# A change to a kernel

A Trainium2 kernel in raw Bass. Each change is traced through the code before it is run; then its result is given, and at the end why.

## The inputs

From the reference program:

~~~python
kernel_name = 'mk_vit_tower_cls_d1_tok_img256_59db6a'
~~~

The reference program's inputs, by name, type and shape:

~~~text
x: float32 [16, 3, 384, 384]
cls_tok: float32 [1, 1, 256]
L0_tok_conv_w: float32 [256, 3, 16, 16]
L0_tok_conv_b: float32 [256]
L0_tok_ln_w: float32 [256]
L0_tok_ln_b: float32 [256]
L0_tok_qkv_w: float32 [768, 256]
L0_tok_qkv_b: float32 [768]
L0_tok_proj_w: float32 [256, 256]
L0_tok_proj_b: float32 [256]
L0_tok_ff_w1: float32 [1024, 256]
L0_tok_ff_b1: float32 [1024]
L0_tok_ff_w2: float32 [256, 1024]
L0_tok_ff_b2: float32 [256]
L0_attn_W0: float32 [512, 256]
L0_attn_b0: float32 [512]
L0_attn_W1: float32 [512, 256]
L0_attn_b1: float32 [512]
L0_ffn_router_w1: float32 [256, 128]
L0_ffn_router_b1: float32 [128]
L0_ffn_router_w2: float32 [128, 6]
L0_ffn_router_b2: float32 [6]
L0_ffn_expert_w1: float32 [6, 256, 256]
L0_ffn_expert_b1: float32 [6, 256]
L0_ffn_expert_w2: float32 [6, 256, 256]
L0_ffn_expert_b2: float32 [6, 256]
L0_ffn_expert_w3: float32 [6, 256, 256]
L0_ffn_expert_b3: float32 [6, 256]
~~~

## The kernel

This version passes the check below. Parts that the changes do not touch are left out, as marked.

~~~python
from contextlib import ExitStack
import numpy as np
import concourse.bass as bass
from concourse import mybir
ALU = mybir.AluOpType
ACT = mybir.ActivationFunctionType
AX_X = mybir.AxisListType.X
F32 = mybir.dt.float32
F16 = mybir.dt.float16
U32 = mybir.dt.uint32
P = 128
IMAGES, CHANNELS, SIDE, PATCH = 16, 3, 384, 16
D = 256
M = D // P
PATCHES = (SIDE // PATCH) ** 2
TOKENS = IMAGES * PATCHES
SEQ = PATCHES + 1
KP = CHANNELS * PATCH * PATCH // P
HF = 1024
MH = HF // P
HEADS, WINDOW = 8, 64
HD = D // HEADS
EXPERTS = 6
ROUTER = D // 2
N = 384
CH = 2
STEPS = TOKENS // (N * CH)
PAIRS = N // (2 * WINDOW)
WINDOWS = N // WINDOW
VALUES = 2
VROWS = WINDOWS // VALUES * 4
POSITIONS = 3
assert (N * POSITIONS) % PATCHES == 0
HALF = [SEQ - SEQ // 2, SEQ // 2]
START = [0, HALF[0]]
TILES = 3
TILE = [HALF[0] // TILES + 1, HALF[1] // TILES]
TSTEP = HALF[1] // TILES
WS = 64.0
INV = 1.0 / WS
EPS = 1e-5
def _columns(sizes):
    at, out = 0, {}
    for name, size in sizes:
        out[name] = at
        at += size
    return out, at
WA, WA_COLS = _columns([("conv", KP * D), ("ff1", M * HF), ("ff2", MH * D), ("qkv", M * 3 * D), ("proj", M * D)])
WB, WB_COLS = _columns([("gru0", M * 2 * D), ("gru1", M * 2 * D), ("router1", M * ROUTER),
                        ("expert1", EXPERTS * M * D), ("expert2", EXPERTS * M * D), ("expert3", EXPERTS * M * D)])
BC, BC_COLS = _columns([("conv", M), ("ln_w", M), ("ln_b", M), ("ff1", MH), ("ff2", M), ("qkv", 3 * M), ("proj", M),
                        ("gru0", 2 * M), ("gru1", 2 * M), ("router1", 1), ("expert1", EXPERTS * M),
                        ("expert2", EXPERTS * M), ("router2", EXPERTS), ("router2_w", EXPERTS), ("cls", M)])
WA_PARTS = [(0, KP * D), (WA["ff1"], M * HF), (WA["ff2"], MH * D), (WA["qkv"], M * 3 * D), (WA["proj"], M * D)]
WB_PART = WB_COLS // 15
GROUPS = {"patches": 1, "conv": M, "mean": 1, "var": 1, "up0": MH, "up1": MH, "down0": M, "down1": M,
          "query_key": 2 * M, "value": VALUES, "score": PAIRS, "turn": PAIRS, "mix": PAIRS, "proj": M}
def entry(stage, c, lo=0, hi=None, ahead=0):
    return stage, c, lo, GROUPS[stage] if hi is None else hi, ahead
TOKENIZER = [
    entry("up0", 1, 0, 2), entry("down0", 0), entry("up0", 1, 2, 4), entry("query_key", 0), entry("up0", 1, 4, 6),
    entry("value", 0), entry("score", 0), entry("up0", 1, 6, 8), entry("down0", 1, 0, 1), entry("turn", 0),
    entry("down0", 1, 1, 2), entry("mix", 0), entry("patches", 0, ahead=1),
    entry("query_key", 1), entry("value", 1), entry("proj", 0), entry("score", 1), entry("up1", 0, 0, 4),
    entry("turn", 1), entry("up1", 0, 4, 8), entry("mix", 1), entry("down1", 0), entry("proj", 1),
    entry("patches", 1, ahead=1),
    entry("conv", 0, ahead=1), entry("mean", 0, ahead=1), entry("up1", 1, 0, 3), entry("var", 0, ahead=1),
    entry("up1", 1, 3, 8),
    entry("up0", 0, 0, 2, 1), entry("down1", 1), entry("up0", 0, 2, 5, 1),
    entry("conv", 1, ahead=1), entry("mean", 1, ahead=1), entry("up0", 0, 5, 7, 1), entry("var", 1, ahead=1),
    entry("up0", 0, 7, 8, 1),
]
GROUPS.update({"mean1": 1, "var1": 1, "gru0": 2 * M, "gru1": 2 * M, "mixed": 0, "mean2": 1, "var2": 1, "router1": 1,
               "router2": 1, "weights": 1, "share": EXPERTS})
LAG2, LAG3 = 1, 3
def expert_steps():
    for n in range(EXPERTS + LAG3):
        if n < EXPERTS:
            yield 1, n
        if 0 <= n - LAG2 < EXPERTS:
            yield 2, n - LAG2
        if 0 <= n - LAG3 < EXPERTS:
            yield 3, n - LAG3
# ... lines 84 to 96 left out
LAYER = layer_phase(0, 0) + layer_phase(1, 1)
def parts_of(body):
    return {"first": [e for e in body if e[4]], "body": body, "last": [e for e in body if not e[4]]}
def rotate(body, places, repeats, start=None, has=lambda stage, n: True):
    filled = dict(start or {p: 0 for p in places})
    plans = {}
# ... lines 103 to 107 left out
    for part, seq in sequences.items():
# ... lines 109 to 112 left out
            if k >= len(places):
                before = seq[k - len(places)]
            elif part == "first":
                before = None
            else:
                before = ends[p][:3] + (ends[p][3] - 1,)
            plan[s, c, n] = (p, filled[p] + k // len(places), uses[p] if part == "body" else 0, before)
        plans[part] = plan
        for p in places:
            filled[p] += uses[p] * (repeats - 1 if part == "body" else 1)
    return plans, filled
TOKENIZER_SIGNALS = {
    "raw_hi": 1, "raw_lo": 1, "conv_out": M, "mean_out": 1, "squared": 1, "var_out": 1, "inverse": 1, "normed": 1,
    "affine": M, "residual": 1, "x0_hi": 1, "x0_lo": 1, "up0_out": MH, "up0_hi": MH, "up0_lo": MH, "down0_out": M,
    "down0_hi": M, "down0_lo": M, "query_key_out": 2 * M, "q_hi": M, "q_lo": M, "k_lo": M, "v_hi": VALUES,
    "value_out": VALUES, "score_top": PAIRS, "score_out": PAIRS, "prob_exp": PAIRS, "prob_sum": PAIRS,
    "prob_rec": PAIRS, "prob_out": PAIRS, "turn_hi": PAIRS, "turn_out": PAIRS, "mix_out": PAIRS, "mix_hi": PAIRS,
    "mix_lo": PAIRS, "proj_out": M, "attended": M, "x1_hi": M, "x1_lo": M, "up1_out": MH, "up1_hi": MH,
    "up1_lo": MH, "down1_out": M, "tokens_out": M,
}
FULL_USERS = {"query_key": "k_lo", "up0": "up0_lo", "up1": "up1_lo", "down0": "down0_lo", "mix": "mix_lo",
              "proj": "attended", "down1": "tokens_out"}
RING = 2
def full_signal(stage, n):
    if stage == "query_key":
        return ("q_lo", n) if n < M else ("k_lo", n - M)
    return FULL_USERS[stage], n
ROUTE_STEPS = 19
LAYER_SIGNALS = {
# ... lines 142 to 151 left out
def build_program(nc, patches, pos, wa, wb, cols, b3, ident, out, images=IMAGES):
    steps = images * PATCHES // (N * CH)
    tok = nc.dram_tensor("tokens_dram", (P, M, TOKENS), F32, kind="Internal").ap()
    with ExitStack() as whole:
        def sb(ctx, name, shape, dt=F32):
            return ctx.enter_context(nc.sbuf_tensor(name, shape, dt))
        def sem(name):
            return whole.enter_context(nc.semaphore(name))
# ... lines 160 to 163 left out
        col = sb(whole, "col", [P, BC_COLS])
        ncol = sb(whole, "ncol", [P, BC_COLS])
        epsc = sb(whole, "epsc", [P, 1])
        scale = sb(whole, "scale", [P, 1])
        ones = sb(whole, "ones", [P, P])
# ... lines 169 to 175 left out
        bank = [whole.enter_context(nc.psum_tensor("bank%d" % b, [P, 512], F32)) for b in range(8)]
        consts_loaded, consts_made = sem("consts_loaded"), sem("consts_made")
        wa_loaded = [sem("wa_loaded%d" % n) for n in range(len(WA_PARTS))]
# ... lines 179 to 184 left out
        S = {n: sem(n) for n in TOKENIZER_SIGNALS}
        half_loaded = [sem("half_loaded%d" % c) for c in range(CH)]
        out_stored = [sem("out_stored%d" % c) for c in range(CH)]
        L = {n: sem(n) for n in LAYER_SIGNALS}
        def count(signals, name, t, n=0):
            return signals[name] * (t + CH) + n + 1
        def weight(block, base, k, width, a, b):
            return block[:, base + k * width + a:base + k * width + b]
        def bias(table, name, m, a=0, b=P):
            return table[a:b, BC[name] + m:BC[name] + m + 1]
        def product(pe, o, terms):
            for k, ((wh, wl), (xh, xl)) in enumerate(terms):
                pe.matmul(o, wh, xh, start=(k == 0), stop=False)
                pe.matmul(o, wh, xl, start=False, stop=False)
                mm = pe.matmul(o, wl, xh, start=False, stop=(k == len(terms) - 1))
            return mm
        plan_a, filled = rotate(TOKENIZER, list(range(8)), steps, has=lambda stage, n: stage != "patches")
        plan_b, _ = rotate(LAYER, list(range(6)), images, filled, has=lambda stage, n: stage != "expert3")
        plan_full, full_uses = rotate(TOKENIZER, list(range(RING)), steps, has=lambda stage, n: stage in FULL_USERS)
        def run_parts(eng, repeats, part, settle=None):
            part(-1, "first")
            if settle is not None:
                settle()
            with eng.Fori(0, repeats - 1) as i:
                part(i, "body")
            part(repeats - 1, "last")
        with ExitStack() as ctx:
            raw = sb(ctx, "raw", [P, CH, KP * N])
            table = sb(ctx, "table", [P, CH, M * N])
            pat_h = sb(ctx, "pat_h", [P, CH, KP * N], F16)
            pat_l = sb(ctx, "pat_l", [P, CH, KP * N], F16)
            z = sb(ctx, "z", [P, CH, M, N])
            res = sb(ctx, "res", [P, CH, M, N])
            vexp_h = sb(ctx, "vexp_h", [P, CH, WINDOWS * 4, 2 * HD], F16)
            vexp_l = sb(ctx, "vexp_l", [P, CH, WINDOWS * 4, 2 * HD], F16)
            kexp_h = sb(ctx, "kexp_h", [P, M, WINDOWS, 4, WINDOW], F16)
            kexp_l = sb(ctx, "kexp_l", [P, M, WINDOWS, 4, WINDOW], F16)
            with ExitStack() as first:
                wraw = sb(first, "wraw", [P, 2, M * HF])
                block = first.enter_context(nc.Block())
                @block.sync
                def _(sp):
                    sp.dma_start(wraw[:, 0, 0:WA_PARTS[0][1]], wa[:, 0:WA_PARTS[0][1]]).then_inc(wa_loaded[0], 16)
                    for c in range(CH):
                        sp.dma_start(raw[:, c, :], patches[c]).then_inc(raw_loaded[c], 16)
                        sp.dma_start(table[:, c, :], pos[c]).then_inc(table_loaded[c], 16)
                    for src, dst in ((cols, col[:, :]), (ident, idf[:, :]), (b3, b3raw[:, :])):
                        sp.dma_start(dst, src).then_inc(consts_loaded, 16)
                    for n, (a, size) in enumerate(WA_PARTS):
                        if n == 0:
                            continue
                        if n >= 2:
                            sp.wait_ge(wa_lo, n - 1)
                        sp.dma_start(wraw[:, n % 2, 0:size], wa[:, a:a + size]).then_inc(wa_loaded[n], 16)
                @block.scalar
                def _(act):
                    for n, (a, size) in enumerate(WA_PARTS):
                        act.wait_ge(wa_loaded[n], 16)
                        act.activation(wah[:, a:a + size], wraw[:, n % 2, 0:size], ACT.Copy, scale=WS).then_inc(wa_hi, 1)
                @block.vector
                def _(dve):
                    for name, per in TOKENIZER_SIGNALS.items():
                        dve.sem_inc(S[name], per * CH)
                    for name, per in LAYER_SIGNALS.items():
                        dve.sem_inc(L[name], per * CH)
                    for c in range(CH):
                        dve.sem_inc(tokens_stored[c], 16)
                        dve.sem_inc(out_stored[c], 16)
                    for n, (a, size) in enumerate(WA_PARTS):
                        dve.wait_ge(wa_hi, n + 1)
                        dve.scalar_tensor_tensor(wal[:, a:a + size], wraw[:, n % 2, 0:size], WS, wah[:, a:a + size],
                                                 ALU.mult, ALU.subtract).then_inc(wa_lo, 1)
                @block.gpsimd
                def _(pool):
                    pool.memset(ones[:, :], 1.0 / D).then_inc(consts_made, 1)
                    pool.memset(epsc[:, :], EPS).then_inc(consts_made, 1)
                    pool.memset(scale[:, :], WS).then_inc(consts_made, 1)
                    for t in (kexp_h, kexp_l, vexp_h, vexp_l):
                        pool.memset(t[:], 0.0).then_inc(consts_made, 1)
                    pool.wait_ge(consts_loaded, 48)
                    pool.tensor_scalar(ncol[:, :], col[:, :], -1.0, None, ALU.mult).then_inc(consts_made, 1)
                    pool.tensor_copy(idh[:, :], idf[:, :]).then_inc(consts_made, 1)
                    pool.tensor_copy(sel[:, :], b3raw[:, D:D + EXPERTS * P]).then_inc(consts_made, 1)
                    pool.tensor_scalar(b3raw[:, 0:D], b3raw[:, 0:D], WS, None, ALU.mult).then_inc(consts_made, 1)
                    pool.wait_ge(consts_made, 11)
                    pool.tensor_copy(b3h[:, :], b3raw[:, 0:D]).then_inc(consts_made, 1)
                    pool.wait_ge(consts_made, 12)
                    pool.tensor_tensor(b3l[:, :], b3raw[:, 0:D], b3h[:, :], ALU.subtract).then_inc(consts_made, 1)
            with ExitStack() as second:
                hid_h = sb(second, "hid_h", [P, CH, MH, N], F16)
                hid_l = sb(second, "hid_l", [P, CH, MH, N], F16)
                x_h = sb(second, "x_h", [P, CH, M, N], F16)
                x_l = sb(second, "x_l", [P, CH, M, N], F16)
# ... lines 278 to 287 left out
                def at(name, t, n=0):
                    return count(TOKENIZER_SIGNALS, name, t, n)
                def product_of(eng, i, part, key):
                    b, k, step, _ = plan_a[part][key]
                    eng.wait_ge(bank_full[b], i * step + k + 1)
                    return bank[b]
                @block.sync
                def _(sp):
                    with sp.Fori(0, steps - 1) as i:
                        for c in range(CH):
                            sp.wait_ge(S["raw_lo"], at("raw_lo", CH * i + c))
                            sp.dma_start(raw[:, c, :], patches[bass.ds(CH * i + CH + c, 1)].rearrange("a p n -> (a p) n")
                                         ).then_inc(raw_loaded[c], 16)
                        for c in range(CH):
                            sp.wait_ge(S["residual"], at("residual", CH * i + c))
                            sp.dma_start(table[:, c, :], pos[bass.ds(CH * i + CH + c, 1)].rearrange("a p n -> (a p) n")
                                         ).then_inc(table_loaded[c], 16)
                        for c in range(CH):
                            sp.wait_ge(S["tokens_out"], at("tokens_out", CH * i + c, M - 1))
                            sp.dma_start(tok[:, :, bass.ds((CH * i + c) * N, N)], z[:, c, :, :]).then_inc(tokens_stored[c], 16)
                    for c in range(CH):
                        sp.wait_ge(S["tokens_out"], at("tokens_out", CH * (steps - 1) + c, M - 1))
                        sp.dma_start(tok[:, :, (CH * (steps - 1) + c) * N:(CH * steps - CH + c + 1) * N], z[:, c, :, :]
                                     ).then_inc(tokens_stored[c], 16)
                    for c in range(CH):
                        sp.wait_ge(tokens_stored[c], 16 * steps + 16)
                @block.gpsimd
                def _(pool):
                    with pool.Fori(0, WB_COLS // WB_PART) as n:
                        cut = bass.ds(n * WB_PART, WB_PART)
                        pool.dma_start(wbraw[:, :], wb[:, cut]).then_inc(wb_loaded, 16)
                        pool.wait_ge(wb_loaded, 16 * n + 16)
                        pool.tensor_tensor(wbraw[:, :], wbraw[:, :], scale[:, 0:1].broadcast_to([P, WB_PART]),
                                           ALU.mult).then_inc(wb_scaled, 1)
                        pool.wait_ge(wb_scaled, n + 1)
                        pool.tensor_copy(wbh[:, cut], wbraw[:, :]).then_inc(wb_hi, 1)
                        pool.wait_ge(wb_hi, n + 1)
                        pool.tensor_tensor(wbl[:, cut], wbraw[:, :], wbh[:, cut], ALU.subtract).then_inc(wb_lo, 1)
                        pool.wait_ge(wb_lo, n + 1)
                @block.tensor
                def _(pe):
                    def stages(i, part):
                        def group(key, ready=None):
                            b, _, _, before = plan_a[part][key]
                            s = None if before is None else before[0]
                            if ready is not None:
                                pe.wait_ge(S[ready[0]], at(*ready))
                            if s is not None and (ready is None or ready[0] != s + "_out"):
                                pe.wait_ge(S[s + "_out"], at(s + "_out", CH * (i + before[3]) + before[1], before[2]))
                            return bank[b], bank_full[b]
                        def linear(stage, c, lo, hi, ready, name, ktiles, width, xh, xl):
                            for m in range(lo, hi):
                                o, filled = group((stage, c, m), ready if m == lo else None)
                                product(pe, o[:, 0:N], [
                                    ([weight(w, WA[name], k, width, m * P, m * P + P) for w in (wah, wal)], (xh(k), xl(k)))
                                    for k in range(ktiles)]).then_inc(filled, 1)
                        for stage, c, lo, hi, ahead in parts_of(TOKENIZER)[part]:
                            t = CH * (i + ahead) + c
                            xs = (lambda k, c=c: x_h[:, c, k, :]), (lambda k, c=c: x_l[:, c, k, :])
                            if stage == "conv":
                                linear(stage, c, lo, hi, ("raw_lo", t), "conv", KP, D, lambda k: pat_h[:, c, k * N:(k + 1) * N],
                                       lambda k: pat_l[:, c, k * N:(k + 1) * N])
                            elif stage in ("mean", "var"):
                                src, ready = (z, ("conv_out", t, M - 1)) if stage == "mean" else (res, ("squared", t))
                                o, filled = group((stage, c, 0), ready)
                                for m in range(M):
                                    mm = pe.matmul(o[:, 0:N], ones[:, :], src[:, c, m, :], start=(m == 0), stop=(m == M - 1))
                                mm.then_inc(filled, 1)
                            elif stage in ("up0", "up1"):
                                ready = ("x0_lo", t) if stage == "up0" else ("x1_lo", t, M - 1)
                                linear(stage, c, lo, hi, ready, "ff1", M, HF, *xs)
                            elif stage in ("down0", "down1"):
                                ready = ("up0_lo" if stage == "down0" else "up1_lo", t, MH - 1)
                                linear(stage, c, lo, hi, ready, "ff2", MH, D, lambda k: hid_h[:, c, k, :], lambda k: hid_l[:, c, k, :])
                            elif stage == "query_key":
                                linear(stage, c, lo, hi, ("down0_lo", t, M - 1), "qkv", M, 3 * D, *xs)
                            elif stage == "value":
                                for n in range(lo, hi):
                                    o, filled = group((stage, c, n))
                                    for w in range(WINDOWS // VALUES):
                                        a = (n * (WINDOWS // VALUES) + w) * WINDOW
                                        for r in range(2):
                                            mm = product(pe, o[r * 64:r * 64 + 64, w * P:w * P + P], [
# ... lines 371 to 373 left out
                                                for k in range(M)])
                                    mm.then_inc(filled, 1)
                            elif stage == "score":
                                pe.wait_ge(S["q_lo"], at("q_lo", t, M - 1))
                                pe.wait_ge(S["k_lo"], at("k_lo", t, M - 1))
                                for p in range(lo, hi):
                                    o, filled = group((stage, c, p))
                                    for w in range(2):
                                        a = (2 * p + w) * WINDOW
                                        for f in range(M):
                                            mm = product(pe, o[w * WINDOW:(w + 1) * WINDOW, f * 256:(f + 1) * 256], [
                                                ([x[:, c, f, a:a + WINDOW] for x in (q_h, q_l)],
                                                 [x[:, f, 2 * p + w, :, :].rearrange("p a b -> p (a b)") for x in (kexp_h, kexp_l)])])
                                    mm.then_inc(filled, 1)
                            elif stage == "turn":
                                for p in range(lo, hi):
                                    o, filled = group((stage, c, p), ("prob_out", t, p))
                                    for h in range(4):
                                        mm = pe.transpose(o[:, h * P:(h + 1) * P],
                                                          prob[:, c, p, 2 * h:2 * h + 2, :].rearrange("p a b -> p (a b)"), idf[:, :])
                                    mm.then_inc(filled, 1)
                            elif stage == "mix":
                                for p in range(lo, hi):
                                    o, filled = group((stage, c, p), ("turn_out", t, p))
                                    for h in range(4):
                                        for w in range(2):
                                            r = (h % 2) * 2 * HD
                                            a = (h // 2) * P + w * WINDOW
                                            mm = product(pe, o[r:r + 2 * HD, a:a + WINDOW], [
                                                ([x[:, c, (2 * p + w) * 4 + h, :] for x in (vexp_h, vexp_l)],
                                                 [x[:, p, h, w * WINDOW:(w + 1) * WINDOW] for x in (pt_h, pt_l)])])
                                    mm.then_inc(filled, 1)
                            elif stage == "proj":
                                linear(stage, c, lo, hi, ("mix_lo", t, PAIRS - 1), "proj", M, D, *xs)
                    def settle():
                        pe.wait_ge(S["up0_out"], at("up0_out", 0, MH - 1))
                        pe.wait_ge(S["var_out"], at("var_out", 1))
                    run_parts(pe, steps, stages, settle)
                @block.scalar
                def _(act):
                    act.wait_ge(consts_made, 13)
                    def stages(i, part):
                        def keep(key):
                            r, _, _, before = plan_full[part][key]
                            if before is not None:
                                name, n = full_signal(before[0], before[2])
                                act.wait_ge(S[name], at(name, CH * (i + before[3]) + before[1], n))
                            return full[:, r, :]
                        for stage, c, lo, hi, ahead in parts_of(TOKENIZER)[part]:
                            t = CH * (i + ahead) + c
                            if stage == "conv":
                                act.wait_ge(tokens_stored[c], 16 * (i + ahead) + 16)
                                for m in range(lo, hi):
                                    o = product_of(act, i, part, (stage, c, m))
                                    act.activation(z[:, c, m, :], o[:, 0:N], ACT.Identity, bias=bias(col, "conv", m),
                                                   scale=INV).then_inc(S["conv_out"], 1)
                            elif stage == "patches":
                                act.wait_ge(raw_loaded[c], 16 * (i + ahead) + 16)
                                act.activation(pat_h[:, c, :], raw[:, c, :], ACT.Copy).then_inc(S["raw_hi"], 1)
                            elif stage == "mean":
                                act.wait_ge(S["mean_out"], at("mean_out", t))
                                act.activation(res[:, c, :, :], z[:, c, :, :], ACT.Square).then_inc(S["squared"], 1)
                            elif stage == "var":
                                o = product_of(act, i, part, (stage, c, 0))
                                act.activation(std[:, c, :], o[:, 0:N], ACT.Sqrt, bias=epsc[:, 0:1]).then_inc(S["var_out"], 1)
                                act.wait_ge(S["normed"], at("normed", t))
                                for m in range(M):
                                    act.activation(res[:, c, m, :], z[:, c, m, :], ACT.Identity, bias=bias(col, "ln_b", m),
                                                   scale=bias(col, "ln_w", m)).then_inc(S["affine"], 1)
                            elif stage in ("up0", "up1"):
                                for m in range(lo, hi):
                                    f = keep((stage, c, m))
                                    o = product_of(act, i, part, (stage, c, m))
                                    act.activation(f, o[:, 0:N], ACT.Gelu_apprx_tanh, bias=bias(col, "ff1", m),
# ... lines 448 to 484 left out
                            elif stage == "mix":
                                for p in range(lo, hi):
# ... lines 487 to 491 left out
                                    a.then_inc(S["mix_out"], 1)
                    run_parts(act, steps, stages, lambda: act.wait_ge(S["up0_lo"], at("up0_lo", 0, MH - 1)))
                @block.vector
                def _(dve):
                    def stages(i, part):
                        def kept(key):
                            return full[:, plan_full[part][key][0], :]
                        def split(src, hi, lo, hi_name, lo_name, t, n=0):
                            dve.tensor_copy(hi, src).then_inc(S[hi_name], 1)
                            dve.wait_ge(S[hi_name], at(hi_name, t, n))
                            dve.tensor_tensor(lo, src, hi, ALU.subtract).then_inc(S[lo_name], 1)
                        for stage, c, lo, hi, ahead in parts_of(TOKENIZER)[part]:
                            t = CH * (i + ahead) + c
                            zc, rc = (x[:, c, :, :] for x in (z, res))
                            if stage == "patches":
                                dve.wait_ge(S["raw_hi"], at("raw_hi", t))
                                dve.tensor_tensor(pat_l[:, c, :], raw[:, c, :], pat_h[:, c, :], ALU.subtract).then_inc(S["raw_lo"], 1)
                            elif stage == "mean":
                                o = product_of(dve, i, part, (stage, c, 0))
                                dve.tensor_tensor(zc, zc, o[:, 0:N].unsqueeze(1).broadcast_to([P, M, N]),
                                                  ALU.subtract).then_inc(S["mean_out"], 1)
                            elif stage == "var":
                                dve.wait_ge(S["var_out"], at("var_out", t))
                                dve.reciprocal(std[:, c, :], std[:, c, :]).then_inc(S["inverse"], 1)
                                dve.wait_ge(S["inverse"], at("inverse", t))
                                dve.tensor_tensor(zc, zc, std[:, c, :].unsqueeze(1).broadcast_to([P, M, N]),
                                                  ALU.mult).then_inc(S["normed"], 1)
                                dve.wait_ge(S["affine"], at("affine", t, M - 1))
                                dve.wait_ge(table_loaded[c], 16 * (i + ahead) + 16)
                                dve.tensor_tensor(rc.rearrange("p m n -> p (m n)"), rc.rearrange("p m n -> p (m n)"),
                                                  table[:, c, :], ALU.add).then_inc(S["residual"], 1)
                                dve.wait_ge(S["residual"], at("residual", t))
                                split(rc, x_h[:, c, :, :], x_l[:, c, :, :], "x0_hi", "x0_lo", t)
# ... lines 525 to 555 left out
                            elif stage == "score":
                                for p in range(lo, hi):
                                    o = product_of(dve, i, part, (stage, c, p)).rearrange("p (h k) -> p h k", h=HEADS)
                                    dve.tensor_reduce(top[:, c, p, :], o, AX_X, ALU.max).then_inc(S["score_top"], 1)
                                    dve.wait_ge(S["score_top"], at("score_top", t, p))
                                    dve.tensor_tensor(prob[:, c, p, :, :], o, top[:, c, p, :].unsqueeze(2).broadcast_to([P, HEADS, WINDOW]),
                                                      ALU.subtract).then_inc(S["score_out"], 1)
                                for p in range(lo, hi):
                                    pr, rr = prob[:, c, p, :, :], rec[:, c, p, :]
                                    dve.wait_ge(S["prob_exp"], at("prob_exp", t, p))
                                    dve.tensor_reduce(rr, pr, AX_X, ALU.add).then_inc(S["prob_sum"], 1)
                                    dve.wait_ge(S["prob_sum"], at("prob_sum", t, p))
                                    dve.reciprocal(rr, rr).then_inc(S["prob_rec"], 1)
                                    dve.wait_ge(S["prob_rec"], at("prob_rec", t, p))
                                    dve.scalar_tensor_tensor(pr, pr, WS, rr.unsqueeze(2).broadcast_to([P, HEADS, WINDOW]),
                                                             ALU.mult, ALU.mult).then_inc(S["prob_out"], 1)
                            elif stage == "turn":
                                for p in range(lo, hi):
                                    dve.wait_ge(S["turn_hi"], at("turn_hi", t, p))
                                    b = plan_a[part][stage, c, p][0]
                                    hi, lo = (x[:, p, :, :].rearrange("p a b -> p (a b)") for x in (pt_h, pt_l))
                                    dve.tensor_tensor(lo, bank[b][:, :], hi, ALU.subtract).then_inc(S["turn_out"], 1)
                            elif stage == "mix":
                                for p in range(lo, hi):
# ... lines 580 to 582 left out
                            elif stage == "proj":
                                for m in range(lo, hi):
                                    dve.wait_ge(S["proj_out"], at("proj_out", t, m))
                                    dve.tensor_tensor(res[:, c, m, :], kept((stage, c, m)), res[:, c, m, :], ALU.add).then_inc(S["attended"], 1)
                                    dve.wait_ge(S["attended"], at("attended", t, m))
                                    if m == 0:
                                        product_of(dve, i, part, (stage, c, M - 1))
                                    split(res[:, c, m, :], x_h[:, c, m, :], x_l[:, c, m, :], "x1_hi", "x1_lo", t, m)
                            elif stage == "down1":
                                for m in range(lo, hi):
                                    dve.wait_ge(S["down1_out"], at("down1_out", t, m))
                                    dve.tensor_tensor(z[:, c, m, :], kept((stage, c, m)), res[:, c, m, :], ALU.add).then_inc(S["tokens_out"], 1)
                    run_parts(dve, steps, stages)
        with ExitStack() as ctx:
# ... lines 597 to 635 left out
            def at(name, t, n=0):
                return count(LAYER_SIGNALS, name, t, n)
            def product_of(eng, i, part, key):
                b, k, step, _ = plan_b[part][key]
                eng.wait_ge(bank_full[b], i * step + k + 1)
                return bank[b]
            def cut(c):
                return slice(START[c], START[c] + HALF[c])
            @block.sync
            def _(sp):
                first = [1, START[1]]
                size = [HALF[0] - 1, HALF[1]]
                for c in range(CH):
                    a = first[c]
                    sp.dma_start(hin[:, :, a:a + size[c]], tok[:, :, a - 1:a - 1 + size[c]]).then_inc(half_loaded[c], 16)
                def store(i, c):
                    sp.wait_ge(L["combined"], at("combined", CH * i + c, M - 1))
                    sp.dma_start(out[:, :, bass.ds(i * SEQ + START[c], HALF[c])], ob[:, :, cut(c)]).then_inc(out_stored[c], 16)
                def load(i, c):
                    sp.wait_ge(L["mixed"], at("mixed", CH * i + c))
                    a = first[c]
                    sp.dma_start(hin[:, :, a:a + size[c]], tok[:, :, bass.ds((i + 1) * PATCHES + a - 1, size[c])]
                                 ).then_inc(half_loaded[c], 16)
                with sp.Fori(0, images - 1) as i:
                    for c in range(CH):
                        load(i, c)
                    for c in range(CH):
                        store(i, c)
                for c in range(CH):
                    store(images - 1, c)
                for c in range(CH):
                    sp.wait_ge(out_stored[c], 16 * images + 16)
            @block.gpsimd
            def _(pool):
                pool.memset(chance[:], -1.0).then_inc(layer_consts, 1)
                for e in range(EXPERTS):
                    pool.memset(number[:, :, e:e + 1], float(e)).then_inc(layer_consts, 1)
            @block.tensor
            def _(pe):
                pe.wait_ge(layer_consts, 2 + EXPERTS)
                def stages(i, part):
                    def group(key, ready=None):
                        b, _, _, before = plan_b[part][key]
                        s = None if before is None else before[0]
                        if ready is not None:
                            pe.wait_ge(L[ready[0]], at(*ready))
                        if s is not None and (ready is None or ready[0] != s + "_out"):
                            pe.wait_ge(L[s + "_out"], at(s + "_out", CH * (i + before[3]) + before[1], before[2]))
                        return bank[b], bank_full[b]
                    for stage, c, lo, hi, ahead in parts_of(LAYER)[part]:
                        t = CH * (i + ahead) + c
                        w = HALF[c]
                        if stage[:-1] in ("mean", "var"):
                            if stage == "mean1":
                                pe.wait_ge(half_loaded[c], 16 * (i + ahead) + 16)
                                ready = None
                            else:
# ... lines 693 to 695 left out
                            for m in range(M):
                                mm = pe.matmul(o[:, 0:w], ones[:, :], src[:, m, cut(c)], start=(m == 0), stop=(m == M - 1))
                            mm.then_inc(filled, 1)
                        elif stage in ("gru0", "gru1"):
                            name = "norm1_lo" if stage == "gru0" else "state0_lo"
# ... lines 701 to 712 left out
                        elif stage == "router2":
                            o, filled = group(("router2", c, 0), ("router1_out", t))
                            for j in range(TILES):
                                a = START[c] + j * TSTEP
                                mm = pe.matmul(o[0:TILE[c], j * EXPERTS:(j + 1) * EXPERTS], rh[:, a:a + TILE[c]],
                                               col[:, BC["router2_w"]:BC["router2_w"] + EXPERTS], start=True, stop=True)
                            mm.then_inc(filled, 1)
                        elif stage == "weights":
                            o, filled = group(("weights", c, 0), ("route", t, ROUTE_STEPS - 1))
                            for j in range(TILES):
                                a = j * TSTEP
                                mm = pe.transpose(o[0:2 * EXPERTS, :].bitcast(F16)[:, a:a + TILE[c]],
                                                  parts[0:TILE[c], c, j, :], idh[0:TILE[c], 0:TILE[c]])
                            mm.then_inc(filled, 1)
                        elif stage == "share":
                            for e in range(EXPERTS):
                                o, filled = group((stage, c, e), ("weights_out", t) if e == 0 else None)
                                pe.matmul(o[:, 0:w], sel[:, e * P:e * P + P], wt[:, cut(c)], start=True, stop=True).then_inc(filled, 1)
                        elif stage[:-1] == "expert":
                            layer, e = int(stage[-1]), lo // M
# ... lines 733 to 743 left out
                            for m in range(M):
# ... lines 745 to 754 left out
                                if e == EXPERTS - 1:
                                    pe.matmul(sums[m][:, 0:w], b3h[:, m * P:m * P + P], wt[:, cut(c)], start=False, stop=False)
                                    pe.matmul(sums[m][:, 0:w], b3l[:, m * P:m * P + P], wt[:, cut(c)],
                                              start=False, stop=True).then_inc(L["sums_full"], 1)
                def settle():
                    pe.wait_ge(L["share_out"], at("share_out", 0, EXPERTS - 1))
                    pe.wait_ge(L["gru1_out"], at("gru1_out", 1, 2 * M - 1))
                run_parts(pe, images, stages, settle)
            @block.scalar
            def _(act):
                def stages(i, part):
                    for stage, c, lo, hi, ahead in parts_of(LAYER)[part]:
                        t = CH * (i + ahead) + c
                        w = HALF[c]
                        if stage[:-1] == "mean":
                            k = stage[-1]
                            act.wait_ge(L[stage + "_out"], at(stage + "_out", t))
                            act.activation(sq[:, :, cut(c)], z[:, :, cut(c)], ACT.Square).then_inc(L["squared" + k], 1)
                        elif stage[:-1] == "var":
                            o = product_of(act, i, part, (stage, c, 0))
                            act.activation(std[:, cut(c)], o[:, 0:w], ACT.Sqrt, bias=epsc[:, 0:1]).then_inc(L[stage + "_out"], 1)
                        elif stage in ("gru0", "gru1"):
                            for n in range(lo, hi):
                                o, m, f = product_of(act, i, part, (stage, c, n)), n // 2, (n % 2) * M + n // 2
                                if n % 2 == 0:
                                    act.activation(forget[:, m, cut(c)], o[:, 0:w], ACT.Sigmoid, bias=bias(ncol, stage, f), scale=-INV)
                                    act.activation(take[:, m, cut(c)], o[:, 0:w], ACT.Sigmoid, bias=bias(col, stage, f),
                                                   scale=INV).then_inc(L[stage + "_out"], 1)
                                else:
                                    act.activation(soft[:, m, cut(c)], o[:, 0:w], ACT.Sigmoid, bias=bias(col, stage, f), scale=INV)
                                    act.activation(cand[:, m, cut(c)], o[:, 0:w], ACT.Relu, bias=bias(col, stage, f),
                                                   scale=INV).then_inc(L[stage + "_out"], 1)
                        elif stage == "router1":
                            o = product_of(act, i, part, ("router1", c, 0))
                            act.activation(rh[:, cut(c)], o[:, 0:w], ACT.Relu, bias=bias(col, "router1", 0),
                                           scale=INV).then_inc(L["router1_out"], 1)
                        elif stage == "router2":
                            lg = logit[0:TILE[c], c, :, :].rearrange("p a b -> p (a b)")
                            act.wait_ge(L["route"], at("route", t, 1))
                            act.activation(lg, lg, ACT.Exp).then_inc(L["router_exp"], 1)
                            act.wait_ge(L["route"], at("route", t, 8))
                            act.activation(gap[0:TILE[c], c, :], gap[0:TILE[c], c, :], ACT.Exp).then_inc(L["router_exp2"], 1)
                        elif stage == "share":
                            for e in range(EXPERTS):
                                o = product_of(act, i, part, (stage, c, e))
                                act.activation(share[:, e, cut(c)], o[:, 0:w], ACT.Copy).then_inc(L["share_out"], 1)
                        elif stage in ("expert1", "expert2"):
                            used, ring = ("h1_lo", full1) if stage == "expert1" else ("h2_lo", full2)
                            for n in range(lo, hi):
                                act.wait_ge(L[used], at(used, t, n - 2))
                                o = product_of(act, i, part, (stage, c, n))
                                act.activation(ring[:, n % M, 0:w], o[:, 0:w], ACT.Relu, bias=bias(col, stage, n),
                                               scale=INV).then_inc(L[stage + "_out"], 1)
                run_parts(act, images, stages)
            @block.vector
            def _(dve):
                dve.tensor_copy(hin[:, :, 0:1], col[:, BC["cls"]:BC["cls"] + M].unsqueeze(2)).then_inc(layer_consts, 1)
                dve.wait_ge(layer_consts, 2 + EXPERTS)
                def stages(i, part):
                    def split(src, hi, lo, hi_name, lo_name, t, n=0):
                        dve.tensor_copy(hi, src).then_inc(L[hi_name], 1)
                        dve.wait_ge(L[hi_name], at(hi_name, t, n))
                        dve.tensor_tensor(lo, src, hi, ALU.subtract).then_inc(L[lo_name], 1)
                    for stage, c, lo, hi, ahead in parts_of(LAYER)[part]:
                        t = CH * (i + ahead) + c
# ... lines 820 to 862 left out
                            def step(d):
                                d.then_inc(L["route"], 1)
                                dve.wait_ge(L["route"], at("route", t, done[0]))
                                done[0] += 1
                            def wide(x):
                                return x.unsqueeze(2).broadcast_to([q, TILES, EXPERTS])
# ... lines 869 to 929 left out
def _by_input(w):
    k, n = w.shape
    return w.reshape(k // P, P, n).transpose(1, 0, 2).reshape(P, -1)
def _positions():
    place = np.arange(PATCHES, dtype=np.float32)[:, None]
    i = np.arange(0, D, 2, dtype=np.float32)
    angle = place * np.exp(-np.log(np.float32(10000.0)) * i / np.float32(D)).astype(np.float32)
    pe = np.stack([np.sin(angle), np.cos(angle)], axis=-1).reshape(PATCHES, D).astype(np.float32)
    every = np.tile(pe, (IMAGES, 1))
    return np.ascontiguousarray(every.reshape(TOKENS // N, N, M, P).transpose(0, 3, 2, 1).reshape(TOKENS // N, P, M * N))
def kernel(x, cls_tok, **w):
# ... lines 941 to 944 left out
    patches = np.asarray(x).reshape(IMAGES, CHANNELS, side, PATCH, side, PATCH).transpose(1, 3, 5, 0, 2, 4)
    patches = patches.reshape(KP, P, TOKENS // N, N).transpose(2, 1, 0, 3).reshape(TOKENS // N, P, KP * N)
# ... lines 947 to 950 left out
    def tall(v):
        return v.reshape(-1, P).T
    rows = [tall(g["tok_" + n]) for n in ("conv_b", "ln_w", "ln_b", "ff_b1", "ff_b2", "qkv_b", "proj_b")]
    rows += [tall(g[n]) for n in ("attn_b0", "attn_b1", "ffn_router_b1", "ffn_expert_b1", "ffn_expert_b2")]
    rows += [np.tile(g["ffn_router_b2"], (P, 1)), g["ffn_router_w2"],
# ... lines 956 to 967 left out
    args = [nc.dram_tensor(k, a.shape, mybir.dt.from_np(a.dtype), kind="ExternalInput").ap() for k, a in arrays.items()]
    args.append(nc.dram_tensor("out", (P, M, IMAGES * SEQ), F32, kind="ExternalOutput").ap())
# ... lines 970 to 973 left out
~~~

## The check

Each version is built for the chip and then run in the instruction-level simulator with its race detector on. The run must end, and the outputs must be finite and agree with the reference within bounds. A version can fail by a data race, a semaphore race, a deadlock, NaN or inf, wrong values, a read of memory that it has not written, or a refusal by the build. The simulator fills memory that was never written with NaN and refuses most reads of bytes that still belong to an earlier tile.

## Change 1, to the kernel above

~~~diff
--- before.py
+++ after.py
@@ -53,7 +53,7 @@
                         ("expert2", EXPERTS * M), ("router2", EXPERTS), ("router2_w", EXPERTS), ("cls", M)])
 WA_PARTS = [(0, KP * D), (WA["ff1"], M * HF), (WA["ff2"], MH * D), (WA["qkv"], M * 3 * D), (WA["proj"], M * D)]
 WB_PART = WB_COLS // 15
-GROUPS = {"patches": 1, "conv": M, "mean": 1, "var": 1, "up0": MH, "up1": MH, "down0": M, "down1": M,
+GROUPS = {"patches": 1, "conv": M, "var": 1, "up0": MH, "up1": MH, "down0": M, "down1": M,
           "query_key": 2 * M, "value": VALUES, "score": PAIRS, "turn": PAIRS, "mix": PAIRS, "proj": M}
 def entry(stage, c, lo=0, hi=None, ahead=0):
     return stage, c, lo, GROUPS[stage] if hi is None else hi, ahead
@@ -64,10 +64,10 @@
     entry("query_key", 1), entry("value", 1), entry("proj", 0), entry("score", 1), entry("up1", 0, 0, 4),
     entry("turn", 1), entry("up1", 0, 4, 8), entry("mix", 1), entry("down1", 0), entry("proj", 1),
     entry("patches", 1, ahead=1),
-    entry("conv", 0, ahead=1), entry("mean", 0, ahead=1), entry("up1", 1, 0, 3), entry("var", 0, ahead=1),
+    entry("conv", 0, ahead=1), entry("up1", 1, 0, 3), entry("var", 0, ahead=1),
     entry("up1", 1, 3, 8),
     entry("up0", 0, 0, 2, 1), entry("down1", 1), entry("up0", 0, 2, 5, 1),
-    entry("conv", 1, ahead=1), entry("mean", 1, ahead=1), entry("up0", 0, 5, 7, 1), entry("var", 1, ahead=1),
+    entry("conv", 1, ahead=1), entry("up0", 0, 5, 7, 1), entry("var", 1, ahead=1),
     entry("up0", 0, 7, 8, 1),
 ]
 GROUPS.update({"mean1": 1, "var1": 1, "gru0": 2 * M, "gru1": 2 * M, "mixed": 0, "mean2": 1, "var2": 1, "router1": 1,
@@ -122,7 +122,7 @@
             filled[p] += uses[p] * (repeats - 1 if part == "body" else 1)
     return plans, filled
 TOKENIZER_SIGNALS = {
-    "raw_hi": 1, "raw_lo": 1, "conv_out": M, "mean_out": 1, "squared": 1, "var_out": 1, "inverse": 1, "normed": 1,
+    "raw_hi": 1, "raw_lo": 1, "conv_out": M, "squared": 1, "var_out": 1, "inverse": 1, "normed": 1,
     "affine": M, "residual": 1, "x0_hi": 1, "x0_lo": 1, "up0_out": MH, "up0_hi": MH, "up0_lo": MH, "down0_out": M,
     "down0_hi": M, "down0_lo": M, "query_key_out": 2 * M, "q_hi": M, "q_lo": M, "k_lo": M, "v_hi": VALUES,
     "value_out": VALUES, "score_top": PAIRS, "score_out": PAIRS, "prob_exp": PAIRS, "prob_sum": PAIRS,
@@ -221,6 +221,8 @@
             kexp_l = sb(ctx, "kexp_l", [P, M, WINDOWS, 4, WINDOW], F16)
             with ExitStack() as first:
                 wraw = sb(first, "wraw", [P, 2, M * HF])
+                wmean = sb(first, "wmean", [P, KP])
+                centered, bias_mean, bias_centered = sem("centered"), sem("bias_mean"), sem("bias_centered")
                 block = first.enter_context(nc.Block())
                 @block.sync
                 def _(sp):
@@ -236,10 +238,19 @@
                         if n >= 2:
                             sp.wait_ge(wa_lo, n - 1)
                         sp.dma_start(wraw[:, n % 2, 0:size], wa[:, a:a + size]).then_inc(wa_loaded[n], 16)
+                @block.tensor
+                def _(pe):
+                    pe.wait_ge(consts_made, 1)
+                    pe.wait_ge(consts_loaded, 48)
+                    pe.matmul(bank[0][:, 0:M], ones[:, :], col[:, BC["conv"]:BC["conv"] + M], start=True, stop=True
+                              ).then_inc(bias_mean, 1)
                 @block.scalar
                 def _(act):
                     for n, (a, size) in enumerate(WA_PARTS):
-                        act.wait_ge(wa_loaded[n], 16)
+                        if n == 0:
+                            act.wait_ge(centered, 2)
+                        else:
+                            act.wait_ge(wa_loaded[n], 16)
                         act.activation(wah[:, a:a + size], wraw[:, n % 2, 0:size], ACT.Copy, scale=WS).then_inc(wa_hi, 1)
                 @block.vector
                 def _(dve):
@@ -250,6 +261,20 @@
                     for c in range(CH):
                         dve.sem_inc(tokens_stored[c], 16)
                         dve.sem_inc(out_stored[c], 16)
+                    conv_w = wraw[:, 0, 0:KP * D].rearrange("p (k o) -> p k o", o=D)
+                    dve.wait_ge(wa_loaded[0], 16)
+                    dve.tensor_reduce(wmean[:, :], conv_w, AX_X, ALU.add).then_inc(centered, 1)
+                    dve.wait_ge(centered, 1)
+                    dve.scalar_tensor_tensor(conv_w, wmean[:, :].unsqueeze(2).broadcast_to([P, KP, D]), -1.0 / D, conv_w,
+                                             ALU.mult, ALU.add).then_inc(centered, 1)
+                    conv_b = col[:, BC["conv"]:BC["conv"] + M]
+                    for m in range(M):
+                        if m == 0:
+                            dve.wait_ge(bias_mean, 1)
+                        else:
+                            dve.wait_ge(bias_centered, m)
+                        dve.tensor_tensor(conv_b, conv_b, bank[0][:, m:m + 1].broadcast_to([P, M]), ALU.subtract
+                                          ).then_inc(bias_centered, 1)
                     for n, (a, size) in enumerate(WA_PARTS):
                         dve.wait_ge(wa_hi, n + 1)
                         dve.scalar_tensor_tensor(wal[:, a:a + size], wraw[:, n % 2, 0:size], WS, wah[:, a:a + size],
@@ -347,11 +372,10 @@
                             if stage == "conv":
                                 linear(stage, c, lo, hi, ("raw_lo", t), "conv", KP, D, lambda k: pat_h[:, c, k * N:(k + 1) * N],
                                        lambda k: pat_l[:, c, k * N:(k + 1) * N])
-                            elif stage in ("mean", "var"):
-                                src, ready = (z, ("conv_out", t, M - 1)) if stage == "mean" else (res, ("squared", t))
-                                o, filled = group((stage, c, 0), ready)
+                            elif stage == "var":
+                                o, filled = group((stage, c, 0), ("squared", t))
                                 for m in range(M):
-                                    mm = pe.matmul(o[:, 0:N], ones[:, :], src[:, c, m, :], start=(m == 0), stop=(m == M - 1))
+                                    mm = pe.matmul(o[:, 0:N], ones[:, :], res[:, c, m, :], start=(m == 0), stop=(m == M - 1))
                                 mm.then_inc(filled, 1)
                             elif stage in ("up0", "up1"):
                                 ready = ("x0_lo", t) if stage == "up0" else ("x1_lo", t, M - 1)
@@ -430,8 +454,7 @@
                             elif stage == "patches":
                                 act.wait_ge(raw_loaded[c], 16 * (i + ahead) + 16)
                                 act.activation(pat_h[:, c, :], raw[:, c, :], ACT.Copy).then_inc(S["raw_hi"], 1)
-                            elif stage == "mean":
-                                act.wait_ge(S["mean_out"], at("mean_out", t))
+                                act.wait_ge(S["conv_out"], at("conv_out", t, M - 1))
                                 act.activation(res[:, c, :, :], z[:, c, :, :], ACT.Square).then_inc(S["squared"], 1)
                             elif stage == "var":
                                 o = product_of(act, i, part, (stage, c, 0))
@@ -506,10 +529,6 @@
                             if stage == "patches":
                                 dve.wait_ge(S["raw_hi"], at("raw_hi", t))
                                 dve.tensor_tensor(pat_l[:, c, :], raw[:, c, :], pat_h[:, c, :], ALU.subtract).then_inc(S["raw_lo"], 1)
-                            elif stage == "mean":
-                                o = product_of(dve, i, part, (stage, c, 0))
-                                dve.tensor_tensor(zc, zc, o[:, 0:N].unsqueeze(1).broadcast_to([P, M, N]),
-                                                  ALU.subtract).then_inc(S["mean_out"], 1)
                             elif stage == "var":
                                 dve.wait_ge(S["var_out"], at("var_out", t))
                                 dve.reciprocal(std[:, c, :], std[:, c, :]).then_inc(S["inverse"], 1)
~~~

### Trace

1. The hunks, in order.
 - `GROUPS`, `TOKENIZER` and `TOKENIZER_SIGNALS` lose the stage "mean" and the signal `mean_out`. This alters the `plan_a` bank rotation.
 - The first block gains `wmean` [128, 6] and the semaphores `centered`, `bias_mean` and `bias_centered`.
 - A new tensor program multiplies `ones` by the conv columns of `col` into `bank[0][:, 0:2]`.
 - Scalar: for n == 0 the wait becomes `centered` >= 2 instead of `wa_loaded[0]`.
 - Vector: centers `wraw[:, 0, 0:1536]` in place, then `col[:, BC["conv"]:BC["conv"] + M]` in place.
 - The second block's tensor program keeps only "var", reading `res`.
 - Scalar: the line `elif stage == "mean":` goes, and a wait on `conv_out` takes its place.
 - Vector: the subtraction of the mean from `zc` goes.

2. Tables. KP = 3*256/128 = 6 and M = 2. After the removal, do any printed "mean" keys remain? The layer uses "mean1" and "mean2", set by `GROUPS.update`, and the printed tokenizer branches no longer name "mean". In `group`, a bank's predecessor is awaited through `S[s + "_out"]`. With no "mean" key in the sequence, no `mean_out` lookup arises from it. Parts of `rotate` are left out, so the new bank numbers are not formed here.

3. Weight centering. `wa_loaded[0]` reaches 16 after the whole first DMA. `tensor_reduce` sums each row of 256 outputs into six values per partition, and `centered` becomes 1. The wait on 1 covers the same-engine read after write, which the Trainium skill's VectorE page says the automatic DRAIN after each op does not make safe. The `scalar_tensor_tensor` adds -sum/256 to each weight, giving `centered` = 2. ScalarE waits for 2 before reading `wraw`. The vector read for `wal` follows `wa_hi` >= 1. The DMA for n = 2 into slot 0 waits for `wa_lo` >= 1. This buffer is ordered from its load to its reuse.

4. Bias arithmetic. `ones` holds 1/256, so column m of `bank[0]` is the sum of bias column m over 128 partitions, divided by 256. The full mean is column 0 plus column 1. Trip m = 0 subtracts column 0 from both bias columns after `bias_mean` >= 1. Trip m = 1 waits for `bias_centered` >= 1 and subtracts column 1 from both. The values come out right. The vector engine may read PSUM, and only one tensor input of each instruction is there.

5. Who else touches `col` in the first block? Three accesses count.
 - The sync queue loads it and increments `consts_loaded`.
 - The tensor program reads it after `pe.wait_ge(consts_loaded, 48)`.
 - GpSimd runs `pool.tensor_scalar(ncol[:, :], col[:, :], -1.0, None, ALU.mult)`, also after `consts_loaded` 48. That operand covers all BC_COLS columns, the conv columns at `BC["conv"]` = 0 and 1 included.

6. Is the GpSimd read ordered before the new vector write? The write's chain is `consts_made` >= 1 and `consts_loaded` >= 48, then the matmul, then `bias_mean` 1, then the vector write. GpSimd's first increment of `consts_made` is the memset of `ones`. Its six further memsets bring the count to 7, and the `ncol` instruction makes it 8. The tensor program needs only 1, so its matmul can run with `ncol` not begun. The vector program waits only on `wa_loaded[0]`, `centered`, `bias_mean` and `bias_centered` up to that write, none of them incremented by GpSimd.

7. The reverse order: does GpSimd wait for the vector write? Its only waits here are `consts_loaded` 48 and, later, `consts_made` 11 and 12. None involves `bias_centered`. So GpSimd's read of conv columns 0 and 1 and the vector engine's in-place writes of them have no ordering in either direction. The Trainium skill's architecture page says engines run in parallel and synchronize only through semaphores, and calls unsynced access to the same memory a hazard. In numbers, both sides are released by the same event, `consts_loaded` = 48. GpSimd starts `ncol` then, provided its memsets are done, and the vector write starts one small matmul later. That the conv part of `ncol` has no printed reader does not order the accesses.

8. PSUM in the first block. `bank[0]` is written once by the matmul and read after `bias_mean`. No other first-block instruction uses it.

9. Second block, scalar. With the `elif` gone, the branch for "patches" reads: copy to `pat_h`, then `act.wait_ge(S["conv_out"], at("conv_out", t, M - 1))`, then Square into `res`. Does "patches" run after "conv" on this engine? In the "first" part the entries are patches 0, patches 1, conv 0 and so on. For i = -1, ahead = 1, c = 0, t is 0. The wait value is 2*(0+2)+1+1 = 6. The vector preamble supplies 2*2 = 4, and the only printed further increments come from the scalar engine's own "conv" branch, behind this wait in the same program. The semaphore stays at 4 and the scalar engine stops for ever.

10. The consequence. The tensor program can fill conv 0, but no scalar evacuation follows and "var" never gets `squared`. This is a certain hang, located in the block after `first`. The first block itself does not depend on it: its waits are all reached, so it runs through, `col` write included.

11. Remaining edits. The vector "var" branch still rests on `var_out`, and `zc` now holds centered conv output, which suits the formula. `wmean` adds 24 bytes a partition. Neither adds an earlier fault.

12. Weighing. Two faults stand: the unordered access to `col` in the first block, and the self-wait on `conv_out` in the second. Both exist on every schedule: no semaphore path joins the `col` accesses, and the self-wait on `conv_out` stands ahead of the scalar engine's own increments. The `col` conflict is met first, while constants are prepared, before the scalar engine reaches "patches". The forecast is that the race detector reports it, with the hang the runner-up if the detector lets the first block through.

Verdict before the run: it fails with a data race (chance of passing: 2 in 100).

### Result

The version failed with a data race.

~~~text
RaceCondition: Single-core race (core 0)
WRITE(col) without proper synchronization with prior op READ(col) which is Pool instruction #13, but this WRITE is only synchronized with Pool instructions through #5.
Prior Instruction I-202 :  PL TensorScalarPtr wait:S[consts_loaded]>=48 out=[dt.float32@ncol_set:[[71, 128], [1, 71]]] in=[dt.float32@col_set:[[71, 128], [1, 71]], -1] op0=AluOpType.mult reverse0=False op1=AluOpType.bypass reverse1=False apply_transpose=False is_tensor_scalar_addr=False is_scalar_tensor_tensor=False is_tensor_tensor_scan=False negate_second_output=False  update:S[consts_made]++1
Current Instruction I-179 : DVE TensorTensor wait:S[bias_mean]>=1 out=[dt.float32@col_set:[[71, 128], [1, 2]]] in=[dt.float32@col_set:[[71, 128], [1, 2]], dt.float32@bank0_set:[[512, 128], [0, 2]]] op=AluOpType.subtract  update:S[bias_centered]++1
~~~

## Trying a fix

Steps 6 and 7 found it: I-202 is the `ncol` read, Pool instruction #13; I-179 is the write behind `bias_mean`, synchronized only through #5. Waiting for `consts_made` 8 ahead of the matmul orders both writes. Step 9's self-wait also needs mending: Square belongs after conv.

~~~diff
--- before.py
+++ after.py
@@ -241,5 +241,5 @@
                 @block.tensor
                 def _(pe):
-                    pe.wait_ge(consts_made, 1)
+                    pe.wait_ge(consts_made, 8)
                     pe.wait_ge(consts_loaded, 48)
                     pe.matmul(bank[0][:, 0:M], ones[:, :], col[:, BC["conv"]:BC["conv"] + M], start=True, stop=True
@@ -452,9 +452,9 @@
                                     act.activation(z[:, c, m, :], o[:, 0:N], ACT.Identity, bias=bias(col, "conv", m),
                                                    scale=INV).then_inc(S["conv_out"], 1)
+                                act.wait_ge(S["conv_out"], at("conv_out", t, M - 1))
+                                act.activation(res[:, c, :, :], z[:, c, :, :], ACT.Square).then_inc(S["squared"], 1)
                             elif stage == "patches":
                                 act.wait_ge(raw_loaded[c], 16 * (i + ahead) + 16)
                                 act.activation(pat_h[:, c, :], raw[:, c, :], ACT.Copy).then_inc(S["raw_hi"], 1)
-                                act.wait_ge(S["conv_out"], at("conv_out", t, M - 1))
-                                act.activation(res[:, c, :, :], z[:, c, :, :], ACT.Square).then_inc(S["squared"], 1)
                             elif stage == "var":
                                 o = product_of(act, i, part, (stage, c, 0))
~~~

Seven memsets and `ncol` make 8, so `bias_mean` now carries the end of the GpSimd read to both vector writes. GpSimd waits for nothing downstream of the matmul, so no cycle arises. Square now follows both conv evacuations, whose `tokens_stored` wait covers the last readers of `res`. The remaining risk is the shorter bank rotation, partly in left-out lines, and a left-out use of the removed stage; both look small. Chance of passing: 86 in 100.

The patched version passed the check.

The run confirms that both hunks together pass; neither was tested alone, no run showed the hang, and the patched version was not run on a chip. The race is cured, with no part of the change undone. The given-up overlap is that of the small matmul, and of the vector work queued behind its `bias_mean`, beside the memsets and `ncol`. A vector wait for `consts_made` 8 before the m = 0 subtract would order the writes too and leave the matmul free.

## Why change 1 failed

The rule comes from the detector's message, and the Trainium skill's architecture page agrees that engines synchronize only through semaphores: an in-place write must be ordered after every other engine's earlier read of the same bytes. Before the change nothing printed wrote `col` after its load, so its readers needed only the load's count.

On a chip this pair would likely spoil nothing: only `ncol` columns 0 and 1 are uncertain, and the printed readers use gate columns. The hang in the scalar branch is a separate fault (not run).

The trace in hindsight. Steps 5 to 7 decided it: the full-width read, the low count awaited, and no wait on GpSimd for the write.

Step 7 is false where it says "the vector write starts one small matmul later": the write also stands behind `wa_loaded[0]`, the `tensor_reduce` and the `scalar_tensor_tensor` on the vector queue.

Step 2 left bank numbers open because parts of `rotate` are left out. The race result does not settle them; the patched version passes with the shorter rotation, which still does not print them.

The second fault, step 9's self-wait, was not run. The patched version lacks it: the wait and Square sit in the "conv" branch, after two increments bring `conv_out` from 4 to 6.

To carry over. When a change starts rewriting a loaded constant table in place, list every other engine's read that touches the rewritten bytes, full-width reads included, and check that semaphores order each with the write, even where what was read from those bytes has no later use.
